# A change to a kernel

A Trainium2 kernel in raw Bass. Each change is traced through the code before it is run; then its result is given, and at the end why.

## The inputs

From the reference program:

~~~python
kernel_name = 'mk_macaron_d2_jaxref_r4_e44e8f'
~~~

The reference program's inputs, by name, type and shape:

~~~text
L0_attn_x: float32 [2, 2048, 256]
L0_attn_Wq: float32 [256, 256]
L0_attn_Wk: float32 [256, 256]
L0_attn_Wv: float32 [256, 256]
L0_attn_Wff: float32 [256, 256]
L0_attn_bff: float32 [256]
L0_ffn_gate_w: float32 [6, 256]
L0_ffn_gate_b: float32 [6]
L0_ffn_ew1: float32 [6, 256, 256]
L0_ffn_ew2: float32 [6, 256, 256]
L0_ffn_ew3: float32 [6, 256, 256]
L0_ffn_fc1: float32 [256, 256]
L0_ffn_fc2: float32 [256, 256]
L0_ffn_fc3: float32 [256, 256]
L1_attn_w_q: float32 [256, 256]
L1_attn_w_k: float32 [256, 256]
L1_attn_w_v: float32 [256, 256]
L1_attn_w_o: float32 [256, 256]
L1_attn_rel_emb: float32 [65, 16]
L1_ffn_wf: float32 [256, 256]
L1_ffn_uf: float32 [256, 256]
L1_ffn_bf: float32 [256]
L1_ffn_wi: float32 [256, 256]
L1_ffn_ui: float32 [256, 256]
L1_ffn_bi: float32 [256]
L1_ffn_wc: float32 [256, 256]
L1_ffn_uc: float32 [256, 256]
L1_ffn_bc: float32 [256]
L1_ffn_wo: float32 [256, 256]
L1_ffn_uo: float32 [256, 256]
L1_ffn_bo: float32 [256]
L1_ffn_in_c: float32 [256]
~~~

## The kernel

This version passes the check below. Parts that the changes do not touch are left out, as marked.

~~~python
from contextlib import ExitStack
import numpy as np
import concourse.bass as bass
from concourse import mybir
ALU = mybir.AluOpType
ACT = mybir.ActivationFunctionType
F32 = mybir.dt.float32
BF16 = mybir.dt.bfloat16
F32R = mybir.dt.float32r
AX_X = mybir.AxisListType.X
P = 128
D = 256
C = D // P
NB, S = 2, 2048
TOK = NB * S
TT = TOK // P
BLK = 512
TB = BLK // P
# ... lines 19 to 21 left out
H, DH = 16, 16
HC = P // DH
# ... lines 24 to 26 left out
        self.nc, self.io = nc, io
# ... lines 28 to 35 left out
        first = [n for n in nums if n - 1 not in nums]
        after = [n + 1 for n in nums if n + 1 not in nums]
# ... lines 38 to 47 left out
    def sb(name, shape, dt=F32):
        return ctx.enter_context(nc.sbuf_tensor(name, shape, dt))
    k.X = sb("X", [P, TT, D])
    k.xn = sb("xn", [P, 2, TB, D])
# ... lines 52 to 55 left out
    k.psum = ctx.enter_context(nc.psum_tensor("psum", [P, 8, BLK], F32))
# ... lines 57 to 59 left out
    def sb(name, shape):
        return ctx.enter_context(k.nc.sbuf_tensor(f"{name}{n}", shape, F32))
# ... lines 62 to 70 left out
        self.xn = sem("ln_xn")
# ... lines 72 to 113 left out
        for half in range(2):
            body(it * 2 + half, half, False)
    for half in range(2):
# ... lines 117 to 121 left out
        for half in range(2):
            body(it * 2 + half, half, False)
    for half in range(2):
# ... lines 125 to 127 left out
        for half in range(2):
            body(it * 2 + half, half, 2)
    for half in range(2):
        body(blocks - 2 + half, half, 1 - half)
def load_stage(k, ctx):
    nc, io = k.nc, k.io
# ... lines 134 to 146 left out
def moe_stage(k, ctx, run):
    nc, io = k.nc, k.io
    sem = lambda name: k.semaphore(f"moe{run}_{name}")
    with ExitStack() as local:
        def sb(name, shape, dt=F32):
            return local.enter_context(nc.sbuf_tensor(f"moe{run}_{name}", shape, dt))
        NW = 3 * C * D
# ... lines 154 to 176 left out
        s_w = sem("weights")
# ... lines 178 to 196 left out
        with nc.Block() as block:
            @block.sync
            def _(sp):
                sp.wait_ge(s_zero, 1)
                sp.dma_start(gwT[:, :, :], io["gwT"][:, :, :]).then_inc(s_w, 16)
                sp.dma_start(gb[:, :], io["gb"][:, :]).then_inc(s_w, 16)
                sp.dma_start(tie[:, :], io["tie"][:, :]).then_inc(s_w, 16)
                for e in range(E + 1):
# ... lines 205 to 212 stand in the diff
                ln.pool_rstd(pool, 0, 0)
                def blockwise(n, half, last):
# ... lines 215 to 223 left out
            def _(pe):
                def transpose(n, half, c):
                    if c == 0:
                        pe.wait_ge(ln.xn, n + 1)
# ... lines 228 to 331 left out
            def _(dve):
# ... lines 333 to 394 left out
                def split(e):
                    dve.wait_ge(w_hi, e + 1)
                    part = slice(e * NW, (e + 1) * NW)
# ... lines 398 to 400 left out
                dve.wait_ge(s_w, 16 * 3)
# ... lines 402 to 423 left out
NH = NB * H
KT = S // P
QB = S // BLK
REL = 32
BAND = REL + P
SKEW = BAND + 1
NEG = -1e18
GROUP = 4
VW = DH + 1
VP = 32
def batch(n):
    return n // (NBLK // NB)
def within(n):
    return n % (NBLK // NB)
# ... lines 438 to 444 stand in the diff
    k.RD = dram(k, "reciprocals", (NH, S))
# ... lines 446 to 461 stand in the diff
    with ExitStack() as local:
        def sb(name, shape, dt=F32):
            return local.enter_context(nc.sbuf_tensor(f"qkvc_{name}", shape, dt))
        NW = 3 * C * D
        HW = H // 2 * REL
# ... lines 467 to 471 left out
        cs = sb("rope", [P, 2, S])
# ... lines 473 to 476 left out
        hmask = sb("hmask", [P, HC])
# ... lines 478 to 482 left out
        s_w = sem("weights")
# ... lines 484 to 496 left out
        W_DMAS = 5
        with nc.Block() as block:
            @block.sync
            def _(sp):
                sp.dma_start(w_in[:, :], io["attn1_w"][:, 0:NW]).then_inc(s_w, 16)
                sp.dma_start(cs[:, :, :], io["rope"][:, :, :]).then_inc(s_w, 16)
                sp.dma_start(hmask[:, :], io["hmask"][:, :]).then_inc(s_w, 16)
                sp.dma_start(relt[:, :, :], io["relT"][:, :, :]).then_inc(s_w, 16)
                row = io["rel"][0:1, :].unsqueeze(1).to_broadcast([P, H, DH])
                sp.dma_start(rel0row[:, :, :], row).then_inc(s_w, 16)
                def store(n, u):
                    kind, e = u // 2, u % 2
                    sp.wait_ge(lo_ready, n * NU + u + 1)
                    dst = k.QC[kind][:, e, bass.ds(batch(n) * H, H), :, bass.ds(within(n) * BLK, BLK)]
                    sp.dma_start(dst.rearrange("t h p c -> (h p) t c"), parts[:, u, :, :].bitcast(F32)).then_inc(s_parts[u], 16)
                def store_rel(n, half):
                    sp.wait_ge(b_free, 2 + n * 2 + 2)
                    dst = k.TD[bass.ds(batch(n) * H, H), :, bass.ds(within(n) * TB, TB), :].rearrange("h p t j -> p h (t j)")
# ... lines 515 to 707 left out
PARTS_ROWS = 3 * DH
TILE_ROWS = 64
FULL_BANKS = 3
WIDE = 2 * BLK
# ... lines 712 to 715 left out
def qkv_full_stage(k, ctx, V):
    nc, io = k.nc, k.io
    sem = lambda name: k.semaphore(f"qkvf_{name}")
    with ExitStack() as local:
        def sb(name, shape, dt=F32):
            return local.enter_context(nc.sbuf_tensor(f"qkvf_{name}", shape, dt))
        NW = 3 * C * D
# ... lines 723 to 729 left out
        s_w = sem("weights")
# ... lines 731 to 743 left out
                def store(n, u):
                    kind, m = u // C, u % C
                    sp.wait_ge(lo_ready, CREDIT + n * NU + u + 1)
                    dst = k.QF[kind][:, bass.ds(batch(n) * D + m * P, P), bass.ds(within(n) * BLK, BLK)]
                    sp.dma_start(dst.rearrange("t p c -> p t c"), parts[:, u, :, :].bitcast(F32)).then_inc(s_parts[u], 16)
# ... lines 749 to 871 left out
def heads_full_stage(k, ctx, V):
    nc, io = k.nc, k.io
    sem = lambda name: k.semaphore(f"full_{name}")
    with ExitStack() as local:
        def sb(name, shape, dt=F32):
            return local.enter_context(nc.sbuf_tensor(f"full_{name}", shape, dt))
# ... lines 878 to 881 left out
        osb = sb("out", [P, 2, BLK])
        mx = sb("tops", [P, 2, KT, 2])
        mm = sb("top", [P, 2, KT])
        rows = sb("rows", [KT, 2, P], F32R)
# ... lines 886 to 899 left out
        pv_done = sem("pv_done")
# ... lines 901 to 906 left out
        o_free = sem("o_free")
        o_stored = [sem(f"o_stored{r}") for r in range(2)]
# ... lines 909 to 912 left out
        def far_of(p):
            return p if p < ROW_AT else p - 1
        def segment(q, left):
            out = [(1, (q + 1) % 4, p) for p in range(AHEAD, SEG)] if left else []
            if left > 1:
                out += [(2, (q + 2) % 4, p) for p in range(AHEAD) if p != ROW_AT]
            return out
        ROW_KT = (SEG - AHEAD + ROW_AT) // 2 - 1
        with nc.Block() as block:
            @block.sync
            def _(sp):
                def load(i, q):
                    sp.wait_ge(pv_done, i * KT + KT)
                    row = bass.ds(i * DH, DH)
                    for base in (0, TILE_ROWS):
                        sp.dma_start(q_sb[base:base + 2 * DH, q, :].bitcast(F32), k.QF[0][0:2, row, :]).then_inc(qk_loaded[q], 16)
                        sp.dma_start(q_sb[base + 2 * DH:base + 3 * DH, q, :].bitcast(F32), k.QF[0][0, row, :]).then_inc(qk_loaded[q], 16)
                        sp.dma_start(k_sb[base:base + DH, q, :].bitcast(F32), k.QF[1][0, row, :]).then_inc(qk_loaded[q], 16)
                        sp.dma_start(k_sb[base + DH:base + 3 * DH, q, :].bitcast(F32), k.QF[1][0:2, row, :]).then_inc(qk_loaded[q], 16)
                def row_load(i, q):
                    sp.wait_ge(row_done, 1 + i + 1)
                    for base in (0, TILE_ROWS):
                        at = base + PARTS_ROWS
                        dst = q_sb[at:at + 1, q, :].bitcast(F32)
                        sp.dma_start(dst, rows[:, q % 2, :].bitcast(F32)).then_inc(row_loaded[q], 16)
                def store(j, r):
                    sp.wait_ge(o_free, 1 + j + 1)
                    for b in range(QB):
                        cols = slice(b * BLK, (b + 1) * BLK)
                        sp.dma_start(k.ND[bass.ds(j * DH, DH), cols], osb[32 * b:32 * b + DH, r, :]).then_inc(o_stored[r], 16)
                        sp.dma_start(k.DD[bass.ds(j, 1), cols], osb[32 * b + DH:32 * b + VW, r, :]).then_inc(o_stored[r], 16)
# ... lines 944 to 952 left out
                def body(i, q):
                    load(i + 3, (q + 3) % 4)
                    store(i - 1, (q + 1) % 2)
                    row_load(i + 1, (q + 1) % 4)
# ... lines 957 to 971 left out
                def body(i, q, left):
                    pool.wait_ge(pv_done, PVC + (i - 1) * KT)
                    src = V[:, bass.ds(i // H, 1), bass.ds(i % H, 1), :, :].rearrange("p a b t d -> p (a b t) d")
                    nc.gpsimd.tensor_copy(vh[:, q % 2, :, 0:DH], src).then_inc(vh_ready, 1)
# ... lines 976 to 1057 left out
                def exps(i, q, kt, units):
                    if units[0] == 0:
                        act.wait_ge(pv_done, PVC + i * KT + kt - 3)
                    for n in units:
                        u = kt * NQ + n
                        act.wait_ge(s_ready, i * NS + u + 1)
                        nc.scalar.activation(pT[:, kt % 4, n * BLK:(n + 1) * BLK], k.psum[:, bank(q, u), :],
                                             ACT.Exp).then_inc(p_ready, 1)
# ... lines 1066 to 1068 left out
                def out(i, r):
                    act.wait_ge(pv_done, PVC + (i + 1) * KT)
                    act.wait_ge(o_stored[r], 16 * (1 + 2 * QB * (i // 2)))
                    nc.scalar.copy(osb[:, r, :], k.psum[:, 7, :]).then_inc(o_free, 1)
                row(0, 0)
                exps(0, 0, 0, (0, 1, 2))
                def body(i, q, left):
                    exps(i, q, 0, (3,))
                    for kt in range(1, KT):
                        exps(i, q, kt, range(NQ))
                        if left and kt == ROW_KT + 1:
                            act.wait_ge(row_loaded[(q + 3) % 4], 32 * ((i + 3) // 4 + (q + 3) % 4 // 3))
                            row(i + 1, (q + 1) % 4)
                    if left:
                        exps(i + 1, (q + 1) % 4, 0, (0, 1, 2))
                    out(i, q % 2)
                full_heads_loop(act, body)
            @block.vector
            def _(dve):
# ... lines 1088 to 1113 left out
                def body(i, q, left):
                    for ahead, h, p in segment(q, left):
                        if p == 1 and ahead == 2:
                            top(i + 1, (q + 1) % 4)
                        far(i + ahead, h, p)
                    if left == 1:
                        top(i + 1, (q + 1) % 4)
                full_heads_loop(dve, body)
NSTEP = KT // 2
# ... lines 1123 to 1131 left out
def step_maxima(n):
    small, large = n, KT - 1 - n
    far = lambda t: max(t * P - REL, 0)
    first = min(far(large), WIDE)
# ... lines 1136 to 1138 left out
    at, second = 0, []
    for t, lo, hi, entry in rest:
        second.append((t, lo, hi, at, entry))
        at = BLK if hi - lo <= BLK else hi - lo
# ... lines 1143 to 1151 left out
def heads_causal_stage(k, ctx, V):
    nc, io = k.nc, k.io
    sem = lambda name: k.semaphore(f"causal_{name}")
    with ExitStack() as local:
        def sb(name, shape, dt=F32):
            return local.enter_context(nc.sbuf_tensor(f"causal_{name}", shape, dt))
        q_sb = sb("q", [P, 4, S], F32R)
        k_sb = sb("k", [P, 4, S], F32R)
# ... lines 1160 to 1174 stand in the diff
        SEG = NF + 1
        LOADS = 8
        PVC = 4 * NSTEP
        PC = NS
        UNITS = [step_units(n) for n in range(NSTEP)]
        MAXIMA = [u for n in range(NSTEP) for u in step_maxima(n)]
# ... lines 1181 to 1186 stand in the diff
        const = sem("const")
        s_ready = sem("s_ready")
        p_ready = sem("p_ready")
        pv_done = sem("pv_done")
# ... lines 1191 to 1193 left out
        mm_ready = sem("mm_ready")
        row_ready = sem("row_ready")
# ... lines 1196 to 1202 stand in the diff
            return 4 + (q + u) % FULL_BANKS
        def slot(q, p):
            return 2 * ((q * SEG + p) % 2)
        def far_of(p):
            return p if p < ROW_AT else p - 1
# ... lines 1208 to 1218 stand in the diff
                out += [(2, (q + 2) % 4, p) for p in range(LEAD) if p != ROW_AT]
            return out
        SIDE = (0, 1, 1, 0, 1)
        ROW_STEP = (SEG - LEAD + ROW_AT + 2) // 3 - 1
# ... lines 1223 to 1247 stand in the diff
                        at = base + PARTS_ROWS
                        dst = q_sb[at:at + 1, q, :].bitcast(F32)
# ... lines 1250 to 1292 stand in the diff
                for q in (2, 3):
                    nc.gpsimd.memset(k_sb[:, q, :].bitcast(F32), 1.0).then_inc(ones, 1)
                pool.wait_ge(const, 1)
                def gather(i, q):
                    pool.wait_ge(pv_done, PVC + (i - 1) * NSTEP)
                    src = V[:, bass.ds(i // H, 1), bass.ds(i % H, 1), :, :].rearrange("p a b t d -> p (a b t) d")
                    nc.gpsimd.tensor_copy(vh[:, q % 2, :, 0:DH], src).then_inc(vh_ready, 1)
                def store_band(i, n):
                    pool.wait_ge(m_free, 2 + i * NF + 3 * n + 3)
                    dst = k.PB[bass.DynSlice(i * KT + n, 2, KT - 1 - 2 * n), 0:P * BAND].rearrange("t (r c) -> r t c", c=BAND)
                    pool.dma_start(dst, band_pair(n)).then_inc(band_stored[n], 16)
                gather(0, 0)
                for p in range(SEG):
                    if p != ROW_AT and far_of(p) % 3 == 2:
                        store_band(0, far_of(p) // 3)
                for p in range(LEAD):
                    if p != ROW_AT and far_of(p) % 3 == 2:
                        store_band(1, far_of(p) // 3)
# ... lines 1311 to 1319 stand in the diff
            @block.tensor
            def _(pe):
                def score(i, q, n, x):
# ... lines 1323 to 1333 left out
                    at = slice(base, base + PARTS_ROWS + 1)
# ... lines 1335 to 1339 left out
                def bias(q, n, x):
                    kt, lo, hi = UNITS[n][x]
                    b = bank(q, n * NU + x)
                    for t, diagonal in unit_bias(UNITS[n][x]):
                        at = (t - lo) * P
# ... lines 1345 to 1352 left out
                def weighted(i, q, n):
                    pe.wait_ge(p_ready, PC + i * NS + (n + 1) * NU)
                    if n == 0:
                        pe.wait_ge(vh_ready, i + 1)
                        pe.wait_ge(o_free, i + 1)
                    for kt in (n, KT - 1 - n):
                        for j in range(QB):
                            tiles = range(kt + (j - kt) % QB, KT, QB)
                            if not tiles:
                                continue
                            first = place(n, tiles[0], kt)
# ... lines 1364 to 1366 left out
                    last.then_inc(pv_done, 1)
# ... lines 1368 to 1414 left out
                def body(i, q, left):
                    ring = segment(q, left)
                    for n in range(NSTEP):
# ... lines 1418 to 1421 left out
                        more = n + 1 < NSTEP or left
# ... lines 1423 to 1440 left out
            def _(act):
                act.sem_inc(p_ready, PC)
                act.sem_inc(o_free, 1)
                act.sem_inc(row_done, 1)
                def exps(i, q, n, units):
                    if units[0] == 0:
                        act.wait_ge(pv_done, PVC + i * NSTEP + n - 1)
                    for x in units:
                        u = n * NU + x
                        kt, lo, hi = UNITS[n][x]
                        first = place(n, lo, kt)
                        act.wait_ge(s_ready, i * NS + u + 1)
                        dst = pT[:, n % 2, first:first + hi - lo, :].rearrange("p t c -> p (t c)")
                        nc.scalar.activation(dst, k.psum[:, bank(q, u), 0:(hi - lo) * P], ACT.Exp).then_inc(p_ready, 1)
# ... lines 1455 to 1477 stand in the diff
                dve.sem_inc(pv_done, PVC)
                dve.sem_inc(m_free, 2)
                for q in (0, 1):
# ... lines 1481 to 1489 stand in the diff
                    kind, pieces = MAXIMA[u]
                    dve.wait_ge(m_ready, i * NF + u + 1)
# ... lines 1492 to 1494 left out
                            last = nc.vector.reduce_max(mx[:, r, t, entry:entry + 1], both[:, off:off + hi - lo], AX_X)
                    else:
# ... lines 1497 to 1505 stand in the diff
                                                                  bt[:, q, t, c0:BAND], 1.0, -3e38, ALU.add, ALU.max,
                                                                  mx[:, r, t, 2:3])
                    last.then_inc(m_free, 1)
                def tops(i, q, first=False):
# ... lines 1510 to 1513 left out
                    if not first:
# ... lines 1515 to 1534 stand in the diff
def alloc_big(k, ctx):
    n = k.scratch = k.scratch + 1
    k.big = ctx.enter_context(k.nc.sbuf_tensor(f"big{n}", [P, 19 * 1024], F32))
def full_attention(k, ctx):
    alloc_full_attention(k, ctx)
    with ExitStack() as local:
        V = local.enter_context(k.nc.sbuf_tensor("full_values", [P, NB, H, KT, DH], F32))
# ... lines 1542 to 1548 left out
def project_full_stage(k, ctx):
    nc, io = k.nc, k.io
    sem = lambda name: k.semaphore(f"proj0_{name}")
    big = k.big
    at = [0]
    def take(n):
        at[0] += n
        return big[:, at[0] - n:at[0]]
    w = take(C * D).rearrange("p (c f) -> p c f", c=C)
    num = take(2 * C * BLK).rearrange("p (r c n) -> p r c n", r=2, c=C)
    rd = take(2 * C * BLK).rearrange("p (r c n) -> p r c n", r=2, c=C)
# ... lines 1560 to 1580 stand in the diff
            sp.dma_start(k.RD.rearrange("i (b c) -> (i b) c", b=QB), rec).then_inc(s_rec, 16)
            sp.wait_ge(s_rec, 32)
            def load(n, half):
                sp.wait_ge(o_ready, (n + 1) * C)
                cols = bass.ds(within(n) * BLK, BLK)
# ... lines 1586 to 1592 stand in the diff
        @block.tensor
        def _(pe):
# ... lines 1595 to 1605 stand in the diff
                    for t2 in range(2):
                        t = 2 * pair + t2
                        for c in range(C):
                            last_mm = nc.tensor.matmul(k.psum[:, 4 + pair, t2 * D:(t2 + 1) * D],
# ... lines 1610 to 1614 left out
        def _(dve):
            dve.sem_inc(o_ready, 2 * C)
            dve.sem_inc(y_free, 2)
            dve.wait_ge(s_rec, 16)
# ... lines 1619 to 1630 stand in the diff
                                            ALU.add).then_inc(s_b, 1)
                    dve.wait_ge(s_b, n * 2 + pair + 1)
                    dve.wait_ge(y_ready, 4 + n * 2 + pair + 1)
                    nc.vector.tensor_tensor(tiles, k.psum[:, 4 + pair, :].rearrange("p (t n) -> p t n", t=2), tiles,
                                            ALU.add).then_inc(y_free, 1)
            looped(dve, NBLK, blockwise)
def project_causal_stage(k, ctx):
    nc, io = k.nc, k.io
    sem = lambda name: k.semaphore(f"proj1_{name}")
    with ExitStack() as local:
        def sb(name, shape, dt=F32):
            return local.enter_context(nc.sbuf_tensor(f"proj1_{name}", shape, dt))
        w = sb("w", [P, C, D])
        num = sb("num", [P, 2, C, BLK])
        rd = sb("recip", [P, 2, C, BLK])
        o = sb("o", [P, 2, C, BLK])
        sm = sb("sum", [P, C, BLK])
        rec = sb("rec", [P, BLK])
# ... lines 1649 to 1653 left out
        jmask = sb("jmask", [P, GROUP])
        dbig = sb("dbig", [P, GROUP, DH])
        s_w, s_rec, s_rc = sem("weights"), sem("recip_dma"), sem("recip")
        s_top = sem("tops")
        s_ld = [sem(f"loaded{r}") for r in range(2)]
# ... lines 1659 to 1664 left out
        o_ready = sem("o_ready")
        y_ready, y_free = sem("y_ready"), sem("y_free")
        W_DMAS = 3 + GROUP
# ... lines 1668 to 1674 stand in the diff
                def band(n, half):
                    sp.wait_ge(tp_ready, (n + 1) * TB)
                    for t in range(TB):
                        tile = bass.DynSlice(batch(n) * H * KT + within(n) * TB + t, H, KT)
                        src = k.PB[tile, 1:1 + P * SKEW].rearrange("h (r c) -> r h c", c=SKEW)[:, :, 0:REL]
                        sp.dma_start(wt[:, half, t, :].rearrange("p (h j) -> p h j", h=H), src).then_inc(s_wt[half], 16)
# ... lines 1681 to 1689 stand in the diff
                wv = io["attn1_w"].rearrange("p (k x) -> p k x", x=C * D)
                sp.dma_start(w[:, :, :].rearrange("p c f -> p (c f)"), wv[:, 3, :]).then_inc(s_w, 16)
                for g in range(GROUP):
                    sp.dma_start(rel[g * REL:(g + 1) * REL, :], io["rel"][1:1 + REL, :]).then_inc(s_w, 16)
                sp.dma_start(rel0[:, :], io["rel"][0:1, :].to_broadcast([P, DH])).then_inc(s_w, 16)
                sp.dma_start(jmask[:, :], io["jmask"][:, :]).then_inc(s_w, 16)
                sp.wait_ge(s_rc, 1)
                sp.dma_start(k.RD.rearrange("i (b c) -> (i b) c", b=QB), rec[:, :]).then_inc(s_rec, 16)
                sp.wait_ge(s_rec, 32)
                load(0, 0)
                band(1, 1)
                load(1, 1)
# ... lines 1702 to 1706 left out
            def _(pe):
                pe.sem_inc(tp_ready, 2 * TB)
                pe.wait_ge(s_w, 16 * W_DMAS)
# ... lines 1710 to 1726 left out
                def out(n, half):
                    pe.wait_ge(o_ready, 2 * C + (n + 1) * C)
# ... lines 1729 to 1749 left out
            def _(act):
# ... lines 1751 to 1754 left out
                def copy(n, t):
                    act.wait_ge(tp_ready, 2 * TB + n * TB + t + 1)
                    if t == 0:
                        act.wait_ge(ex_ready, 2 * C + (n - 1) * C)
                    nc.scalar.copy(wT[:, :, t * P:(t + 1) * P],
                                   k.psum[:, 6 + t % 2, :].rearrange("p (g n) -> p g n", n=P)).then_inc(tp_free, 1)
# ... lines 1761 to 1766 left out
                def blockwise(n, half, left):
                    for t in range(TB):
                        if left > 0:
                            copy(n + 1, t)
# ... lines 1771 to 1774 left out
            def _(dve):
                dve.sem_inc(o_ready, 2 * C)
                dve.sem_inc(y_free, 2)
                def lower(n, half):
                    dve.wait_ge(s_wt[half], 16 * TB * (n // 2 + 1))
                    for t in range(TB):
                        scores = wt[:, half, t, :].rearrange("p (h j) -> p h j", h=H)
# ... lines 1782 to 1788 stand in the diff
                    dve.wait_ge(y_ready, n * 2 + 2)
                    for c in range(C):
                        dve.wait_ge(sum_done, C + n * C + c + 1)
                        nc.vector.tensor_tensor(o[:, half, c, :], sm[:, c, :], rd[:, half, c, :], ALU.mult).then_inc(o_ready, 1)
                def update(n):
                    for pair in range(2):
                        tiles = k.X[:, bass.ds(n * TB + 2 * pair, 2), :]
                        dve.wait_ge(y_ready, 4 + n * 2 + pair + 1)
                        nc.vector.tensor_tensor(tiles, k.psum[:, 4 + pair, :].rearrange("p (t n) -> p t n", t=2), tiles,
# ... lines 1798 to 1801 left out
                dve.wait_ge(s_rec, 16)
                nc.vector.reciprocal(rec[:, :], rec[:, :]).then_inc(s_rc, 1)
                dve.wait_ge(s_w, 16 * W_DMAS)
                nc.vector.tensor_tensor(rel[:, :], rel[:, :], rel0[:, :], ALU.subtract).then_inc(s_rel, 1)
                dve.wait_ge(s_rel, 1)
                nc.vector.tensor_tensor(dbig[:, :, :], rel[:, :].unsqueeze(1).to_broadcast([P, GROUP, DH]),
                                        jmask[:, :].unsqueeze(2).to_broadcast([P, GROUP, DH]), ALU.mult).then_inc(s_rel, 1)
# ... lines 1809 to 1817 left out
def lstm_stage(k, ctx, run):
    nc, io = k.nc, k.io
    sem = lambda name: k.semaphore(f"lstm{run}_{name}")
    big = k.big
    at = [0]
    def take(n):
        at[0] += n
        return big[:, at[0] - n:at[0]]
# ... lines 1826 to 1841 left out
    s_w, s_b0 = sem("weights"), sem("b0")
# ... lines 1843 to 1847 left out
    o_ready = sem("o_ready")
# ... lines 1849 to 1851 left out
    with nc.Block() as block:
# ... lines 1853 to 1953 left out
        def _(dve):
# ... lines 1955 to 1987 left out
            def blockwise(n, r, last):
# ... lines 1989 to 1993 left out
                for i in range(NO):
                    dve.wait_ge(o_ready, n * NO + i + 1)
                    nc.vector.tensor_tensor(pre[:, i % 2, :].rearrange("p (t n) -> p t n", t=2),
                                            k.psum[:, 6 + i % 2, :].rearrange("p (t n) -> p t n", t=2),
                                            bo.unsqueeze(1).to_broadcast([P, 2, D]), ALU.add).then_inc(pre_done, 1)
# ... lines 1999 to 2003 left out
    nc, io = k.nc, k.io
# ... lines 2005 to 2025 left out
def causal_attention(k, ctx):
    with ExitStack() as local:
        V = local.enter_context(k.nc.sbuf_tensor("causal_values", [P, NB, H, KT, DH], F32))
# ... lines 2029 to 2033 left out
def lstm(run):
    def stage(k, ctx):
        with ExitStack() as local:
            alloc_scratch(k, local)
            lstm_stage(k, ctx, run)
    return stage
STAGES = [moe(0), full_attention, moe(1), lstm(0), causal_attention, lstm(1)]
def _tables():
    f = np.float32
    inv = (f(1.0) / f(10000.0) ** (np.arange(0, DH, 2, dtype=f) / f(DH))).astype(f)
    ang = np.outer(np.arange(S, dtype=f), inv).astype(f)
    cos, sin = np.cos(ang).astype(f), np.sin(ang).astype(f)
# ... lines 2046 to 2056 stand in the diff
    return np.ascontiguousarray(w.reshape(n, C, P, o).transpose(2, 0, 1, 3).reshape(P, n * C * o))
def kernel(**inputs):
# ... lines 2059 to 2086 left out
    maps, io = {}, {}
# ... lines 2088 to 2090 left out
        io[name] = nc.dram_tensor(f"in_{name}", v.shape, _mybir.dt.from_np(v.dtype), kind="ExternalInput").ap()
# ... lines 2092 to 2095 left out
~~~

## The check

Each version is built for the chip and then run in the instruction-level simulator with its race detector on. The run must end, and the outputs must be finite and agree with the reference within bounds. A version can fail by a data race, a semaphore race, a deadlock, NaN or inf, wrong values, a read of memory that it has not written, or a refusal by the build. The simulator fills memory that was never written with NaN and refuses most reads of bytes that still belong to an earlier tile. The race detector takes semaphore waits and drains, with what follows from them, as order. Queue order serves between TensorE's matmuls and transposes, except in the row-tile case below; on another engine it does not order a compute instruction's write after an earlier compute instruction's read, whatever the distance. It also counts as data races, when nothing orders them, two engines on one PSUM bank and 32-partition quadrant, reads included; two matmuls from different row tiles of one tiling mode into one bank and quadrant; and two Pool instructions in which different Q7 cores both read or both write the same 16 partitions, the cores being counted from each operand's start partition. A wait on an engine's compute instruction covers its earlier compute instructions. Most reads of SBUF or PSUM bytes last written under another tensor's name are refused, padding included.

## Change 1, to the kernel above

~~~diff
--- before.py
+++ after.py
@@ -205,8 +205,6 @@
                     if e >= 2:
                         sp.wait_ge(w_lo, e - 1)
                     sp.dma_start(w_in[:, e % 2, :], io["moe_w"][:, e * NW:(e + 1) * NW]).then_inc(s_in[e % 2], 16)
-                if run == 1:
-                    fill_bias_tiles(k, sp)
             @block.gpsimd
             def _(pool):
                 nc.gpsimd.memset(pT[:, :, :], 0.0).then_inc(s_zero, 1)
@@ -438,7 +436,8 @@
 def dram(k, name, shape, dt=F32):
     return k.nc.dram_tensor(name, shape, dt, kind="Internal").ap()
 HALF = DH // 2
-FILLS = 4
+BIAS_ROW = KT * BAND + 1
+PAIRS = 4
 def alloc_attention(k, ctx):
     k.ND = dram(k, "out_heads", (NH * DH, S))
     k.DD = dram(k, "denominators", (NH, S))
@@ -446,16 +445,9 @@
     k.QC = [dram(k, f"rot_parts{m}", (2, 2, NH, HALF, S)) for m in range(2)]
     k.MD = dram(k, "row_tops", (NH, P, KT))
     k.TD = dram(k, "rel_scores", (NH, P, KT, REL))
-    k.BB = dram(k, "bias_tiles", (NH * KT * P * SKEW + SKEW,))
+    k.BB = dram(k, "bias_tiles", (NH * P * BIAS_ROW + 1,))
+    k.OD = dram(k, "causal_heads", (NH, VW, S))
     k.PB = dram(k, "band_scores", (NH * KT, P * SKEW + 4))
-    k.filled = k.nc.alloc_semaphore(name="bias_filled")
-def fill_bias_tiles(k, sp):
-    n = NH // FILLS
-    for i in range(FILLS):
-        tiles = k.BB[0:NH * KT * P * SKEW].rearrange("(t x) -> t x", x=P * SKEW)
-        dst = tiles[i * n * KT:(i + 1) * n * KT, 0:P * BAND]
-        src = k.io["bias0"][0:1, :].to_broadcast([n * KT, P * BAND])
-        sp.dma_start(dst, src).then_inc(k.filled, 16)
 def qkv_causal_stage(k, ctx, V):
     nc, io = k.nc, k.io
     sem = lambda name: k.semaphore(f"qkvc_{name}")
@@ -1160,15 +1152,19 @@
         bt = sb("bias", [P, 4, KT, BAND])
         pT = sb("probs", [P, 2, KT + 1, P])
         vh = sb("vh", [P, 2, KT, VP])
-        osb = sb("out", [P, 2, BLK])
+        osb = sb("out", [P, BLK])
         mx = sb("tops", [P, 2, KT, 3])
         top = sb("top", [P, 2, KT])
         turn = sb("turn", [P, 2, NSTEP])
         mm = sb("top_short", [P, 2, KT], F32R)
         rows = sb("rows", [KT, 2, P], F32R)
         negI = sb("negident", [P, P])
-        tail = sb("band_tail", [P, 4, BAND])
-        head = k.xn[:, :, :, :].rearrange("p a b c -> p (a b c)")[:, 0:(KT - 4) * BAND].rearrange("p (t c) -> p t c", c=BAND)
+        HALF_ROW = KT // 2 * BAND
+        skew_rows = sb("skew_rows", [P, HALF_ROW + 1])
+        spare = k.xn[:, :, :, :].rearrange("p a b c -> p (a b c)")
+        bands = spare[:, 0:2 * PAIRS * BAND].rearrange("p (t c) -> p t c", c=BAND)
+        compact = spare[:, 2 * PAIRS * BAND:2 * PAIRS * BAND + KT * REL].rearrange("p (t j) -> p t j", j=REL)
+        mask = spare[:, 2 * PAIRS * BAND + KT * REL:(2 * PAIRS + 1) * BAND + KT * REL]
         NU = 5
         NS = NSTEP * NU
         NF = 3 * NSTEP
@@ -1181,6 +1177,11 @@
         assert all(len(u) == NU for u in UNITS)
         qk_loaded = [sem(f"qk_loaded{q}") for q in range(4)]
         bt_loaded = [sem(f"bt_loaded{q}") for q in range(4)]
+        mask_loaded = sem("mask_loaded")
+        edge_set = sem("edge_set")
+        mask_set = sem("mask_set")
+        rel_loaded = sem("rel_loaded")
+        spread_done = sem("spread_done")
         skewed = sem("skewed")
         row_loaded = [sem(f"row_loaded{q}") for q in range(4)]
         ones = sem("ones")
@@ -1196,7 +1197,7 @@
         row_done = sem("row_done")
         vh_ready = sem("vh_ready")
         o_free = sem("o_free")
-        o_stored = [sem(f"o_stored{r}") for r in range(2)]
+        o_stored = sem("o_stored")
         mm_stored = [sem(f"mm_stored{r}") for r in range(2)]
         band_stored = [sem(f"band_stored{n}") for n in range(NSTEP)]
         def bank(q, u):
@@ -1208,11 +1209,9 @@
         def place(n, t, kt):
             return t + 1 if kt == n else t - kt
         def band_tile(n, i):
-            o = 2 * n + i
-            return head[:, o, :] if o < KT - 4 else tail[:, o - (KT - 4), :]
+            return bands[:, 2 * (n % PAIRS) + i, :]
         def band_pair(n):
-            o = 2 * n
-            return head[:, o:o + 2, :] if o < KT - 4 else tail[:, o - (KT - 4):o - (KT - 4) + 2, :]
+            return bands[:, 2 * (n % PAIRS):2 * (n % PAIRS) + 2, :]
         def segment(q, left):
             out = [(1, (q + 1) % 4, p) for p in range(LEAD, SEG)] if left else []
             if left > 1:
@@ -1223,25 +1222,26 @@
         with nc.Block() as block:
             @block.sync
             def _(sp):
-                def skew(i):
-                    rows = k.BB[1:1 + NH * KT * P * SKEW].rearrange("(h t p c) -> h t p c", h=NH, t=KT, p=P)
-                    dst = rows[bass.ds(i, 1), :, :, 0:REL].rearrange("a t p j -> p (a t) j")
-                    src = k.TD[bass.ds(i, 1), :, :, :].rearrange("a p t j -> p (a t) j")
-                    sp.dma_start(dst, src).then_inc(skewed, 16)
-                def load(i, q, ahead=True):
-                    sp.wait_ge(pv_done, i * NSTEP + NSTEP)
+                def load_rel(i):
+                    if not isinstance(i, int) or i > 0:
+                        sp.wait_ge(spread_done, 2 * i)
+                    sp.dma_start(compact[:, :, :], k.TD[bass.ds(i, 1), :, :, :].rearrange("a p t j -> p (a t) j")).then_inc(rel_loaded, 16)
+                def skew(i, part):
+                    sp.wait_ge(spread_done, 2 * i + part + 1)
+                    lines = k.BB[1:1 + NH * P * BIAS_ROW].rearrange("(h p x) -> h p x", h=NH, p=P)
+                    dst = lines[bass.ds(i, 1), :, part * HALF_ROW:(part + 1) * HALF_ROW + part].rearrange("a p x -> (a p) x")
+                    sp.dma_start(dst, skew_rows[:, 0:HALF_ROW + part]).then_inc(skewed, 16)
+                def load_bias(i, q):
+                    heads = k.BB[0:NH * P * BIAS_ROW].rearrange("(h x) -> h x", h=NH)
+                    src = heads[bass.ds(i, 1), 0:P * KT * BAND].rearrange("a (r t c) -> (a r) t c", r=P, c=BAND)
+                    sp.dma_start(bt[:, q, :, :], src).then_inc(bt_loaded[q], 16)
+                def load(i, q):
                     head_rows = lambda part, x: k.QC[x][part, :, bass.ds(i, 1), :, :]
                     for base in (0, TILE_ROWS):
                         sp.dma_start(q_sb[base:base + 2 * DH, q, :].bitcast(F32), head_rows(slice(0, 2), 0)).then_inc(qk_loaded[q], 16)
                         sp.dma_start(q_sb[base + 2 * DH:base + 3 * DH, q, :].bitcast(F32), head_rows(0, 0)).then_inc(qk_loaded[q], 16)
                         sp.dma_start(k_sb[base:base + DH, q, :].bitcast(F32), head_rows(0, 1)).then_inc(qk_loaded[q], 16)
                         sp.dma_start(k_sb[base + DH:base + 3 * DH, q, :].bitcast(F32), head_rows(slice(0, 2), 1)).then_inc(qk_loaded[q], 16)
-                    sp.wait_ge(skewed, 16 * (i + 1))
-                    tiles = k.BB[0:NH * KT * P * SKEW].rearrange("(t x) -> t x", x=P * SKEW)
-                    src = tiles[bass.ds(i * KT, KT), 0:P * BAND]
-                    sp.dma_start(bt[:, q, :, :], src.rearrange("t (r c) -> r t c", c=BAND)).then_inc(bt_loaded[q], 16)
-                    if ahead:
-                        skew(i + 1)
                 def row_load(i, q):
                     sp.wait_ge(row_done, 1 + i + 1)
                     for base in (0, TILE_ROWS):
@@ -1250,43 +1250,74 @@
                         sp.dma_start(dst, rows[:, q % 2, :].bitcast(F32)).then_inc(row_loaded[q], 16)
                     sp.dma_start(k.MD[bass.ds(i, 1), :, :].rearrange("a p t -> (a p) t"),
                                  mm[:, q % 2, :].bitcast(F32)).then_inc(mm_stored[q % 2], 16)
-                def store(j, r):
+                def store(j):
                     sp.wait_ge(o_free, 1 + j + 1)
                     for b in range(QB):
-                        cols = lambda x: x.rearrange("r (b j n) -> r b j n", j=QB, n=P)[:, :, b, :]
-                        blocks = lambda x: x.rearrange("r (b n) -> r b n", n=P)
-                        sp.dma_start(cols(k.ND[bass.ds(j * DH, DH), :]), blocks(osb[32 * b:32 * b + DH, r, :])).then_inc(o_stored[r], 16)
-                        sp.dma_start(cols(k.DD[bass.ds(j, 1), :]), blocks(osb[32 * b + DH:32 * b + VW, r, :])).then_inc(o_stored[r], 16)
+                        dst = k.OD[bass.ds(j, 1), :, :].rearrange("a r (m b n) -> (a r) m b n", b=QB, n=P)[:, :, b, :]
+                        src = osb[32 * b:32 * b + VW, :].rearrange("r (m n) -> r m n", n=P)
+                        sp.dma_start(dst, src).then_inc(o_stored, 16)
+                sp.sem_inc(o_stored, 16 * QB)
                 for r in range(2):
-                    sp.sem_inc(o_stored[r], 16)
                     sp.sem_inc(mm_stored[r], 16)
                 sp.sem_inc(row_loaded[3], 32)
-                sp.wait_ge(k.filled, 16 * FILLS)
-                skew(0)
+                sp.dma_start(mask, io["bias0"][:, :]).then_inc(mask_loaded, 16)
+                load_rel(0)
+                sp.wait_ge(mask_loaded, 16)
+                sp.dma_start(k.BB[0:1].rearrange("(a x) -> a x", a=1), mask[0:1, 0:1]).then_inc(edge_set, 16)
                 sp.wait_ge(ones, 4)
-                for q in range(3):
-                    load(q, q)
+                load(0, 0)
+                skew(0, 0)
+                skew(0, 1)
+                load_rel(1)
+                load(1, 1)
+                sp.wait_ge(skewed, 32)
+                sp.wait_ge(edge_set, 16)
+                load_bias(0, 0)
+                skew(1, 0)
+                skew(1, 1)
+                load_rel(2)
+                load(2, 2)
+                sp.wait_ge(skewed, 64)
+                load_bias(1, 1)
+                skew(2, 0)
+                skew(2, 1)
+                load_rel(3)
+                sp.wait_ge(skewed, 96)
+                load_bias(2, 2)
                 row_load(0, 0)
                 load(3, 3)
+                skew(3, 0)
+                skew(3, 1)
+                load_rel(4)
+                sp.wait_ge(skewed, 128)
+                load_bias(3, 3)
+                skew(4, 0)
+                skew(4, 1)
+                load_rel(5)
                 row_load(1, 1)
-                def body(i, q):
-                    load(i + 3, (q + 3) % 4)
-                    store(i - 1, (q + 1) % 2)
-                    row_load(i + 1, (q + 1) % 4)
+                def body(i, q, left):
+                    if left > 2:
+                        sp.wait_ge(skewed, 32 * (i + 4))
+                        sp.wait_ge(pv_done, (i + 3) * NSTEP + NSTEP)
+                        load(i + 3, (q + 3) % 4)
+                        load_bias(i + 3, (q + 3) % 4)
+                    if left > 3:
+                        skew(i + 4, 0)
+                    store(i - 1)
+                    if left > 3:
+                        skew(i + 4, 1)
+                    if left > 4:
+                        load_rel(i + 5)
+                    if left:
+                        row_load(i + 1, (q + 1) % 4)
                 with sp.Fori(0, NH // 4 - 2) as it:
                     for q in (1, 2, 3, 4):
-                        body(it * 4 + q, q % 4)
-                for i in range(NH - 7, NH - 3):
-                    load(i + 3, (i + 3) % 4, i + 4 < NH)
-                    store(i - 1, (i - 1) % 2)
-                    row_load(i + 1, (i + 1) % 4)
-                for i in range(NH - 3, NH):
-                    store(i - 1, (i - 1) % 2)
-                    if i + 1 < NH:
-                        row_load(i + 1, (i + 1) % 4)
-                store(NH - 1, (NH - 1) % 2)
+                        body(it * 4 + q, q % 4, 5)
+                for i in range(NH - 7, NH):
+                    body(i, i % 4, NH - 1 - i)
+                store(NH - 1)
+                sp.wait_ge(o_stored, 16 * QB * (NH + 1))
                 for r in range(2):
-                    sp.wait_ge(o_stored[r], 16 * (1 + 2 * QB * NH // 2))
                     sp.wait_ge(mm_stored[r], 16 * (1 + NH // 2))
             @block.gpsimd
             def _(pool):
@@ -1311,9 +1342,6 @@
                 def body(i, q, left):
                     if left:
                         gather(i + 1, (q + 1) % 4)
-                    for ahead, h, p in segment(q, left):
-                        if far_of(p) % 3 == 2:
-                            store_band(i + ahead, far_of(p) // 3)
                 full_heads_loop(pool, body)
                 for n in range(NSTEP):
                     pool.wait_ge(band_stored[n], 16 * NH)
@@ -1455,23 +1483,23 @@
                 def row(i, q):
                     act.wait_ge(row_ready, i + 1)
                     nc.scalar.copy(rows[:, q % 2, :], k.psum[0:KT, slot((q + 1) % 4, ROW_AT), 0:P]).then_inc(row_done, 1)
-                def out(i, r):
+                def out(i):
                     act.wait_ge(pv_done, PVC + (i + 1) * NSTEP)
-                    act.wait_ge(o_stored[r], 16 * (1 + 2 * QB * (i // 2)))
-                    nc.scalar.copy(osb[:, r, :], k.psum[:, 7, :]).then_inc(o_free, 1)
+                    act.wait_ge(o_stored, 16 * QB * (i + 1))
+                    nc.scalar.copy(osb[:, :], k.psum[:, 7, :]).then_inc(o_free, 1)
                 row(0, 0)
                 exps(0, 0, 0, (0, 1, 2))
                 def body(i, q, left):
                     for n in range(NSTEP):
-                        exps(i, q, n, (3, 4))
                         if left and n == ROW_STEP + 1:
                             act.wait_ge(row_loaded[(q + 3) % 4], 32 * ((i + 3) // 4 + (q + 3) % 4 // 3))
                             row(i + 1, (q + 1) % 4)
+                        exps(i, q, n, (3, 4))
                         if n + 1 < NSTEP:
                             exps(i, q, n + 1, (0, 1, 2))
                     if left:
                         exps(i + 1, (q + 1) % 4, 0, (0, 1, 2))
-                    out(i, q % 2)
+                    out(i)
                 full_heads_loop(act, body)
             @block.vector
             def _(dve):
@@ -1481,9 +1509,12 @@
                     nc.vector.memset(k_sb[:, q, :].bitcast(F32), 1.0).then_inc(ones, 1)
                 nc.vector.memset(vh[:, :, :, DH + 1:VP], 0.0)
                 nc.vector.memset(vh[:, :, :, DH:DH + 1], 1.0).then_inc(const, 1)
-                nc.vector.memset(band_tile(0, 0)[:, 0:REL], NEG)
                 nc.vector.memset(mx[:, :, :, :], -3e38)
+                nc.vector.memset(skew_rows[:, HALF_ROW:HALF_ROW + 1], 0.0)
                 nc.vector.tensor_scalar(negI[:, :], k.ident[:, :], -1.0, None, ALU.mult).then_inc(const, 2)
+                dve.wait_ge(mask_loaded, 16)
+                wide = skew_rows[:, 0:HALF_ROW].rearrange("p (t c) -> p t c", c=BAND)
+                nc.vector.tensor_copy(wide, mask.unsqueeze(1).to_broadcast([P, KT // 2, BAND])).then_inc(mask_set, 1)
                 def far(i, q, p, first=False):
                     u = far_of(p)
                     r, b = q % 2, slot(q, p)
@@ -1497,9 +1528,14 @@
                         n = u // 3
                         if n == 0:
                             dve.wait_ge(bt_loaded[q], 16 * (i // 4 + 1))
-                        if not first:
-                            dve.wait_ge(band_stored[n], 16 * i)
-                        nc.vector.memset(turn[:, r, n:n + 1], 0.0)
+                        if n >= PAIRS:
+                            dve.wait_ge(band_stored[n - PAIRS], 16 * (i + 1))
+                        elif not first:
+                            dve.wait_ge(band_stored[n + PAIRS], 16 * i)
+                        if n == 0:
+                            nc.vector.memset(band_tile(0, 0)[:, 0:REL], NEG)
+                        else:
+                            nc.vector.memset(turn[:, r, n:n + 1], 0.0)
                         for side, t in enumerate(pieces):
                             c0 = 0 if t else REL
                             last = nc.vector.tensor_tensor_reduce(band_tile(n, side)[:, c0:BAND], k.psum[:, b + side, c0:BAND],
@@ -1515,20 +1551,39 @@
                         dve.wait_ge(row_done, i)
                     dve.wait_ge(mm_stored[r], 16 * (i // 2 + 1))
                     nc.vector.tensor_copy(mm[:, r, :], top[:, r, :]).then_inc(mm_ready, 1)
+                def spread(i, part):
+                    if part == 0:
+                        dve.wait_ge(rel_loaded, 16 * (i + 1))
+                    if not isinstance(i, int) or i + part > 0:
+                        dve.wait_ge(skewed, 16 * (2 * i + part))
+                    nc.vector.memset(skew_rows[:, HALF_ROW:HALF_ROW + 1], 0.0)
+                    wide = skew_rows[:, 0:HALF_ROW].rearrange("p (t c) -> p t c", c=BAND)
+                    tiles = slice(part * KT // 2, (part + 1) * KT // 2)
+                    nc.vector.tensor_copy(wide[:, :, 0:REL], compact[:, tiles, :]).then_inc(spread_done, 1)
+                dve.wait_ge(mask_set, 1)
+                spread(0, 0)
+                spread(0, 1)
                 dve.wait_ge(const, 3)
                 for p in range(SEG):
                     if p != ROW_AT:
                         far(0, 0, p, True)
+                    if p in (5, 9, 13, 17):
+                        spread(1 + p // 13, (p - 5) // 4 % 2)
+                spread(3, 0)
                 for p in range(LEAD):
                     if p == 1:
                         tops(0, 0, True)
                     if p != ROW_AT:
                         far(1, 1, p)
+                spread(3, 1)
                 def body(i, q, left):
-                    for ahead, h, p in segment(q, left):
+                    more = not isinstance(i, int) or i + 4 < NH
+                    for at, (ahead, h, p) in enumerate(segment(q, left)):
                         if p == 1 and ahead == 2:
                             tops(i + 1, (q + 1) % 4)
                         far(i + ahead, h, p)
+                        if at in (2, 8) and more:
+                            spread(i + 4, at // 8)
                     if left == 1:
                         tops(i + 1, (q + 1) % 4)
                 full_heads_loop(dve, body)
@@ -1560,21 +1615,19 @@
     o = take(2 * C * BLK).rearrange("p (r c n) -> p r c n", r=2, c=C)
     rec = take(BLK)
     bias = take(D)
-    spread = take(P)
     s_w, s_rec, s_rc = sem("weights"), sem("recip_dma"), sem("recip")
     s_ld = [sem(f"loaded{r}") for r in range(2)]
-    rb_ready = sem("rb_ready")
     o_ready = sem("o_ready")
     y_ready = sem("y_ready")
     y_free = sem("y_free")
     s_b = sem("bias_added")
-    W_DMAS = 3
+    W_DMAS = 2
+    LD = 16 * (1 + C)
     with nc.Block() as block:
         @block.sync
         def _(sp):
             wv = io["attn0_w"].rearrange("p (k x) -> p k x", x=C * D)
             sp.dma_start(big[:, 0:C * D], wv[:, 3, :]).then_inc(s_w, 16)
-            sp.dma_start(spread[0:HC, :], io["spread"][:, :]).then_inc(s_w, 16)
             sp.dma_start(bias, io["bff"][0:1, :].to_broadcast([P, D])).then_inc(s_w, 16)
             sp.dma_start(rec, k.DD.rearrange("i (b c) -> (i b) c", b=QB)).then_inc(s_rec, 16)
             sp.wait_ge(s_rc, 1)
@@ -1586,7 +1639,9 @@
                 src = k.ND[bass.ds(batch(n) * D, D), cols]
                 sp.dma_start(num[:, half, :, :], src.rearrange("(c p) n -> p c n", p=P)).then_inc(s_ld[half], 16)
                 src = k.RD[bass.ds(batch(n) * H, H), cols]
-                sp.dma_start(rd[0:HC, half, :, :], src.rearrange("(c h) n -> h c n", h=HC)).then_inc(s_ld[half], 16)
+                for c in range(C):
+                    every = src[c * HC:(c + 1) * HC, :].unsqueeze(1).to_broadcast([HC, DH, BLK])
+                    sp.dma_start(rd[:, half, c, :], every).then_inc(s_ld[half], 16)
             with sp.Fori(0, NBLK // 2) as it:
                 for half in range(2):
                     load(it * 2 + half, half)
@@ -1595,11 +1650,6 @@
             pe.sem_inc(y_ready, 4)
             pe.wait_ge(s_w, 16 * W_DMAS)
             def blockwise(n, half, last):
-                pe.wait_ge(s_ld[half], 32 * (n // 2 + 1))
-                for c in range(C):
-                    pe.wait_ge(o_ready, 2 * C + (n - 1) * C + c + 1)
-                    nc.tensor.matmul(k.psum[:, c, :], spread[0:HC, :], rd[0:HC, half, c, :],
-                                     start=True, stop=True).then_inc(rb_ready, 1)
                 pe.wait_ge(o_ready, 2 * C + (n + 1) * C)
                 for pair in range(2):
                     pe.wait_ge(y_free, n * 2 + pair + 1)
@@ -1619,12 +1669,11 @@
             nc.vector.reciprocal(rec, rec).then_inc(s_rc, 1)
             dve.wait_ge(s_w, 16 * W_DMAS)
             def blockwise(n, half, last):
-                dve.wait_ge(s_ld[half], 32 * (n // 2 + 1))
+                dve.wait_ge(s_ld[half], LD * (n // 2 + 1))
                 for c in range(C):
-                    dve.wait_ge(rb_ready, n * C + c + 1)
                     if c == 0:
                         dve.wait_ge(y_ready, 4 + (n - 1) * 2)
-                    nc.vector.tensor_tensor(o[:, half, c, :], k.psum[:, c, :], num[:, half, c, :], ALU.mult).then_inc(o_ready, 1)
+                    nc.vector.tensor_tensor(o[:, half, c, :], rd[:, half, c, :], num[:, half, c, :], ALU.mult).then_inc(o_ready, 1)
                 for pair in range(2):
                     tiles = k.X[:, bass.ds(n * TB + 2 * pair, 2), :]
                     nc.vector.tensor_tensor(tiles, tiles, bias.unsqueeze(1).to_broadcast([P, 2, D]),
@@ -1668,7 +1717,7 @@
         with nc.Block() as block:
             @block.sync
             def _(sp):
-                sp.dma_start(rec[:, :], k.DD.rearrange("i (b c) -> (i b) c", b=QB)).then_inc(s_rec, 16)
+                sp.dma_start(rec[:, :], k.OD[:, DH, :].rearrange("i (b c) -> i b c", b=QB)).then_inc(s_rec, 16)
                 for b in range(NB):
                     src = k.MD[b * H:(b + 1) * H, :, :].rearrange("h p t -> p h t")
                     sp.dma_start(tops[:, b * H:(b + 1) * H, :], src).then_inc(s_top, 16)
@@ -1681,9 +1730,9 @@
                 def load(n, half):
                     sp.wait_ge(o_ready, (n + 1) * C)
                     cols = bass.ds(within(n) * BLK, BLK)
-                    src = k.ND[bass.ds(batch(n) * D, D), cols]
-                    sp.dma_start(num[:, half, :, :], src.rearrange("(c p) n -> p c n", p=P)).then_inc(s_ld[half], 16)
                     for c in range(C):
+                        src = k.OD[bass.ds(batch(n) * H + c * HC, HC), 0:DH, cols]
+                        sp.dma_start(num[:, half, c, :], src).then_inc(s_ld[half], 16)
                         src = k.RD[bass.ds(batch(n) * H + c * HC, HC), cols].unsqueeze(1).to_broadcast([HC, DH, BLK])
                         sp.dma_start(rd[:, half, c, :], src).then_inc(s_ld[half], 16)
                 band(0, 0)
@@ -1782,7 +1831,7 @@
                         top = tops[:, bass.ds(batch(n) * H, H), bass.ds(within(n) * TB + t, 1)].to_broadcast([P, H, REL])
                         nc.vector.tensor_tensor(scores, scores, top, ALU.subtract).then_inc(lower_done, 1)
                 def combine(n, half):
-                    dve.wait_ge(s_ld[half], 48 * (n // 2 + 1))
+                    dve.wait_ge(s_ld[half], 64 * (n // 2 + 1))
                     for c in range(C):
                         dve.wait_ge(ex_ready, 2 * C + n * C + c + 1)
                         nc.vector.tensor_tensor(sm[:, c, :], k.psum[:, 2 + c, :], num[:, half, c, :], ALU.add).then_inc(sum_done, 1)
@@ -2046,11 +2095,10 @@
     pair = np.arange(P) % HALF
     rope = np.stack([cos.T[pair], sin.T[pair]], axis=1).astype(f)
     r, c = np.arange(P)[:, None], np.arange(BAND)[None, :]
-    mask = np.where(c - REL > r, f(NEG), f(0)).astype(f).reshape(1, P * BAND)
+    mask = np.where((c >= REL) & (c < BAND - 1 - r), f(NEG), f(0)).astype(f)
     hm = (np.arange(P)[:, None] // HALF % HC == np.arange(HC)[None, :]).astype(f)
-    spread = np.ascontiguousarray((np.arange(P)[None, :] // DH == np.arange(HC)[:, None]).astype(f))
     jm = (np.arange(P)[:, None] // REL == np.arange(GROUP)[None, :]).astype(f)
-    return {"rope": rope, "bias0": mask, "hmask": hm, "jmask": jm, "spread": spread}
+    return {"rope": rope, "bias0": mask, "hmask": hm, "jmask": jm}
 def _feature_major(ws):
     w = np.stack([np.asarray(x).T for x in ws])
     n, i, o = w.shape
~~~

### Trace

1. The diff, in order.
   - MoE and `dram`: `fill_bias_tiles`, `FILLS` and `k.filled` go. `BIAS_ROW`, `PAIRS = 4` and `k.OD` come, and `k.BB` is reshaped.
   - Causal heads, buffers: `osb` becomes one buffer. `skew_rows` is added, and `bands`, `compact` and `mask` are cut from `k.xn`. Five semaphores are added; `o_stored` becomes one.
   - `band_tile`/`band_pair` now index a ring of four pairs.
   - Sync: `load_rel`, a two-part `skew`, `load_bias`, a new prologue and body.
   - Pool: the body loses its loop over `segment`.
   - ACT: `row` moves ahead of `exps(..., (3, 4))`; `out` uses one `osb`.
   - Vector: mask copy, ring waits in the far pass, `spread`.
   - Projection 0: `rd` is broadcast by DMA, and the spreading matmul goes. Projection 1 reads `k.OD`. The tables get a new mask.

2. Do the pieces of `k.xn` fit? NSTEP = 16 // 2 = 8 and BAND = 160. `bands` takes 8*160 = 1280, `compact` 16*32 = 512 and `mask` 160, in all 1952 of 2*4*256 = 2048. They are disjoint and share one tensor name.

3. Is the new skew correct? Row p is written at `1 + p*(KT*BAND+1)`, and element (r,t,c) is read at `r*KT*BAND + t*BAND + c`. With p = r the offset inside the row is t*160 + c - 1 - r.
   - For c > r the column is c-1-r: relative scores for 0..31, then NEG from 32 up to 158-r. The mask gives NEG for columns below 159-r, which fits.
   - For c <= r the read lands in the previous tile at a column of at least 159-r, where the mask is 0.
   - For t = 0 it lands in the tail of row r-1, or in the extra zero column when c = r.
   - For r = c = 0 it reads `BB[0]`, written from `mask[0:1, 0:1]` = 0; `edge_set` is waited for before `load_bias(0, 0)`.
   The values agree.

4. Are `compact` and `skew_rows` reused safely? `spread(0, 0)` waits `rel_loaded` 16, and `load_rel(1)` waits `spread_done` 2. `spread(0, 1)` waits `skewed` 16, and `skew(0, 1)` waits `spread_done` 2, so each increment of `skewed` is consumed before the next DMA can start. The last column is set before the copy that carries `spread_done`. Middle trip: `spread(4, 0)` waits `skewed` 128, and `skew(3, 1)` brings it to 128. This closes.

5. Can the prologue stall? SEG = 25, and the spreads at p = 5, 9, 13, 17 are (1,0), (1,1), (2,0), (2,1). Sync issues `load_bias(0, 0)` before `skew(1, 0)`, so the far pass of head 0 can start. `spread(3, 1)` needs `skewed` 112, which follows `row_load(0, 0)`; its row comes from `tops(0, 0, True)` earlier on Vector. No cycle shows in the printed lines; the PE lines are left out.

6. The band ring. A far pass with n >= 4 waits `dve.wait_ge(band_stored[n - PAIRS], 16 * (i + 1))`; one with n < 4 waits `dve.wait_ge(band_stored[n + PAIRS], 16 * i)`.
   - Head 0, n = 4 needs `band_stored[0]` >= 16. Pool's first prologue loop runs `store_band(0, n)` for all eight n, so this is met.
   - Head 1, n = 0 needs `band_stored[4]` >= 16, also met by head 0.
   The ring makes Vector depend on each store promptly, so the supply of stores must be followed through the body.

7. Who issues the stores for later heads? Pool's prologue has head 0 for p in `range(SEG)` and head 1 for p in `range(LEAD)`. The body formerly ran `store_band(i + ahead, far_of(p) // 3)` over `segment(q, left)`. The change deletes these three lines and leaves only `gather(i + 1, (q + 1) % 4)`. `store_band` is local to Pool's function, and no hunk adds a call on Pool or another engine. The printed new Pool body is complete.

8. Is some store still reached by other means? LEAD's definition is left out, but `segment` uses `range(LEAD, SEG)` for the rest of a head, with ROW_STEP built from SEG - LEAD. The last far index, 23, belongs to p = 24, which for head 1 falls in the body whenever LEAD < 25. So `band_stored[7]` gets only head 0's increment and stays at 16.

9. Run on. In Vector's first body, i = 0, the segment covers head 1 for p >= LEAD and then head 2 for p < LEAD. Any far pass of head 1 with n >= 4 needs `band_stored[n-4]` >= 32, which holds only for the pairs that the head 1 prologue stored. Head 2's n = 3 needs `band_stored[7]` >= 16*2 = 32; the value is 16. Vector stops there at the latest. Even if it did not, Pool ends with `pool.wait_ge(band_stored[n], 16 * NH)` = 512, and at most two stores per n were issued, giving 32. The wait can never be met on any schedule.

10. Is there an earlier fault elsewhere?
   - `osb`: ACT waits `o_stored` 64*(i+1), with a credit of 64 and four stores of 16 each per head. For i = 0 that is 64, for i = 1 it is 128. Fine.
   - ACT's move of `row`: at i = 0, `row_loaded[3]` must reach 32, which the Sync credit gives.
   - `load(i + 3)`: `pv_done` >= (i+4)*8 against PVC = 32 means that head i-1 is finished. Fine.
   - The `turn` memset is skipped for n = 0, where `band_tile(0, 0)[:, 0:REL]` is written instead, after the ring wait. This does not affect completion.
   - Projection 0 counts 16*(1+2) = 48 per half for three DMAs, and W_DMAS 2 matches two weight loads. Projection 1's 64 matches four DMAs.
   - Removing `k.filled` leaves no waiter, since its wait goes too.
   None of these fails ahead of the causal body.

11. Forecast: the skew rewrite holds, and so do the counts that can be checked. The removed Pool loop takes away the only producer of `band_stored` past the first heads, while Vector and the final Pool wait still demand it per head. That is certain on every schedule, so the run should hang in the causal heads stage.

Verdict before the run: it deadlocks (chance of passing: 3 in 100).

### Result

The version deadlocked.

~~~text
DeadlockException: Deadlock detected!
simulate(): machine quiescent with 46 timeline(s) still parked — deadlock:
  core 0 I-18166: parked on SemWait { wait: SyncWait { sync_type: semaphore, id: 113, ant_name: Some("causal_row_done"), wait_mode: sem_ge_imm, wait_value: Some(3), wait_reg: None }, receive_overhead_ns: 0 }
  core 0 I-19157: parked on SemWait { wait: SyncWait { sync_type: semaphore, id: 109, ant_name: Some("causal_m_free"), wait_mode: sem_ge_reg, wait_value: None, wait_reg: Some("PE_tmp_19154") }, receive_overhead_ns: 29 }
  core 0 I-21613: parked on SemWait { wait: SyncWait { sync_type: semaphore, id: 112, ant_name: Some("causal_row_ready"), wait_mode: sem_ge_reg, wait_value: None, wait_reg: Some("Activation_tmp_21610") }, receive_overhead_ns: 8 }
[cut]
~~~

## Trying a fix

Steps 7 to 9 found it: the deleted Pool loop. `causal_row_done` 3 is Sync's `row_load(1, 1)`; `causal_row_ready` on ACT and `causal_m_free` on PE likely trail Vector's stalled head 1. Vector's own wait falls in the cut part. Restoring the loop resupplies `band_stored`.

~~~diff
--- before.py
+++ after.py
@@ -1343,4 +1343,7 @@
                     if left:
                         gather(i + 1, (q + 1) % 4)
+                    for ahead, h, p in segment(q, left):
+                        if far_of(p) % 3 == 2:
+                            store_band(i + ahead, far_of(p) // 3)
                 full_heads_loop(pool, body)
                 for n in range(NSTEP):
~~~

Each head again gives one store per pair, so `band_stored[n]` can reach 16 * NH and the ring waits follow the stores. `gather(i + 1, ...)` needs only heads through i-1, already finished by the preceding body, so it should not block the ring. Reuse of a pair waits for its store. The remaining risk is a second fault in the new skew or in ACT's moved `row`, whose PE side is left out; success looks likely. Chance of passing: 88 in 100.

The patched version passed the check.

The pass confirms the cause: with Pool's loop back, every store wait is met and the run ends. The patch cures the fault, adds no order beyond what the kernel had, and gives up only the deletion of those three lines; the four-pair ring and the new skew stay. That PE's wait trails Vector's stall was likely, a reading that rests partly on left-out lines. The patched version was not run on a chip.

## Why change 1 failed

A wait for at least a count ends only if the increments already made and those that can still be issued reach that count. Here Vector's per-head waits and Pool's drain at 16 * NH set the counts. Before the change, Pool's body issued one `store_band` per pair for each later head, so supply matched. Those stores also fill `k.PB`, which projection 1 reads. A chip would hang too, since by the code nothing left could satisfy the waits.

The trace in hindsight. The forecast was right. Steps 7 to 9 decided it, and 512 against at most 32 holds on recount. Step 9's other bound also holds: head 2, n = 3 needs `band_stored[7]` at 32 and finds 16. Step 8, and with it this bound, rested on LEAD, left out, being below 25; the final Pool wait needs no such assumption. Step 5 left the prologue open for unseen PE lines; the patched version shares that prologue and settles it under the check, as it does the skew values, the `osb` credits and the projection counts. Which wait stopped Vector first stays open.

To carry over. When a change deletes instructions that increment a semaphore, find every remaining wait on that semaphore and recount its supply over the whole run, including any final drain. A prologue call that still increments it counts only for its own increments, here those of heads 0 and 1.
